# A change to a kernel

A Trainium2 kernel in Tile. Each change is traced through the code before it is run; then its result is given, and at the end why.

## The inputs

From the reference program:

~~~python
kernel_name = 'mk_conv_seq_d2_conv_nhwc256_4ca787'
~~~

The reference program's inputs, by name, type and shape:

~~~text
x: float32 [4, 64, 256, 256]
L0_conv_z: float32 [1, 256, 33]
L0_conv_Xw1: float32 [33, 64]
L0_conv_Xb1: float32 [64]
L0_conv_Xw2: float32 [64, 64]
L0_conv_Xb2: float32 [64]
L0_conv_Xw3: float32 [64, 64]
L0_conv_Xb3: float32 [64]
L0_conv_Xwo: float32 [64, 64]
L0_conv_Xfreq: float32 [1, 64]
L0_conv_Yw1: float32 [33, 64]
L0_conv_Yb1: float32 [64]
L0_conv_Yw2: float32 [64, 64]
L0_conv_Yb2: float32 [64]
L0_conv_Yw3: float32 [64, 64]
L0_conv_Yb3: float32 [64]
L0_conv_Ywo: float32 [64, 64]
L0_conv_Yfreq: float32 [1, 64]
L0_conv_bias: float32 [64]
L1_conv_weights: float32 [64, 256, 256]
L1_conv_gamma: float32 [64]
L1_conv_beta: float32 [64]
~~~

## The kernel

This version passes the check below.

~~~python
import math
from contextlib import ExitStack
import concourse.bass as bass
import concourse.tile as tile
from concourse import bass_isa, mybir
from concourse._compat import with_exitstack
F32 = mybir.dt.float32
AF = mybir.ActivationFunctionType
ALU = mybir.AluOpType
RED = bass_isa.ReduceOp
PSUM = bass.MemoryType.PSUM
DRAM = bass.MemoryType.DRAM
B, C, S = 4, 64, 256
P = 128
EMB = 33
FFT = 2 * S
GW = S + P // 2
COPIES = 4
H = P // 2
BN_EPS = 1e-5
COL = slice(0, 7, 2)
ROW0 = slice(2, 7, 2)
ROW1 = slice(0, 7, 3)
ROUND = 1.5 * 2.0**23
PI2 = 6.283185005
@with_exitstack
def conv_scores_bn_kernel(
    ctx: ExitStack,
    tc: tile.TileContext,
    xT: bass.AP,
    wl: bass.AP,
    zT: bass.AP,
    fw: bass.AP,
    fb: bass.AP,
    decay: bass.AP,
    decay0: bass.AP,
    chan: bass.AP,
    eye: bass.AP,
    out: bass.AP,
):
    nc = tc.nc
    const = ctx.enter_context(tc.tile_pool(name="const", bufs=1))
    dram = ctx.enter_context(tc.tile_pool(name="dram", bufs=1, space=DRAM))
    ld = ctx.enter_context(tc.tile_pool(name="ld", bufs=3))
    wk = ctx.enter_context(tc.tile_pool(name="wk", bufs=2))
    sm = ctx.enter_context(tc.tile_pool(name="sm", bufs=3))
    xts, ws, hs = {}, {}, {}
    def load_xt(c, v, n):
        if not n:
            xts[c, v] = ld.tile([P, 4, S], F32, tag=f"xt{v}", name=f"xt_{c}_{v}", bufs=4)
        part = bass.ts(n, 2)
        nc.sync.dma_start(xts[c, v][:, part], xT[c, v, :, part])
    PARTS = ((0, 0), (1, 0), (0, 1), (1, 1))
    def load_w(c):
        w = ld.tile([P, 10, H], F32, tag="w", name=f"w_{c}", bufs=2)
        nc.sync.dma_start(w, wl[c])
        ws[c] = w
    ctx.enter_context(tc.manual_schedule())
    zT_sb = const.tile([EMB, S], F32, name="zT_sb")
    nc.sync.dma_start(zT_sb, zT)
    fw_sb = const.tile([P, 4, P], F32, name="fw_sb")
    nc.scalar.dma_start(fw_sb[:EMB, 0, :], fw[:EMB, 0, :])
    fb_sb = const.tile([P, 4], F32, name="fb_sb")
    nc.sync.dma_start(fb_sb, fb)
    nc.scalar.dma_start(fw_sb[:, 1:, :], fw[:, 1:, :])
    eps = const.tile([P, 1], F32, name="eps")
    nc.vector.memset(eps, BN_EPS)
    ones = const.tile([P, H], F32, name="ones")
    nc.vector.memset(ones, 1.0)
    each = const.tile([P, 2, P], F32, name="each")
    nc.vector.memset(each[:, 0], -1.0 / (B * S * S))
    nc.vector.memset(each[:, 1], 1.0 / (B * S * S))
    warm = const.tile([P, 1], F32, name="warm")
    nc.scalar.activation(warm, eps, AF.Sin)
    decay0_sb = const.tile([P, 2, S], F32, name="decay0_sb")
    nc.sync.dma_start(decay0_sb, decay0)
    decay_sb = const.tile([P, S], F32, name="decay_sb")
    nc.sync.dma_start(decay_sb, decay)
    for part in PARTS:
        load_xt(0, *part)
    eye_sb = const.tile([P, P], F32, name="eye_sb")
    nc.sync.dma_start(eye_sb, eye)
    chan_sb = const.tile([P, 3, C], F32, name="chan_sb")
    nc.sync.dma_start(chan_sb.rearrange("p a c -> p (a c)"), chan.to_broadcast([P, 3 * C]))
    load_w(0)
    for part in PARTS:
        load_xt(1, *part)
    g_sb = const.tile([P, GW], F32, name="g_sb")
    nc.vector.memset(g_sb[:, S:], 0.0)
    g0_sb = const.tile([P, 2, GW], F32, name="g0_sb")
    nc.vector.memset(g0_sb[:, :, S:], 0.0)
    turns = const.tile([P, 1], F32, name="turns")
    g_dram = dram.tile([COPIES, C, 2, GW], F32, name="g_dram")
    hs[0] = ld.tile([P, 2, GW], F32, tag="toep", name="toep_0")
    with tc.tile_pool(name="fps", bufs=4, space=PSUM) as fps:
        nc.vector.tensor_scalar(turns, fb_sb[:, 3:4], 1.0 / (2.0 * math.pi), None, ALU.mult)
        halves = [zT_sb[:, bass.ts(n, P)] for n in range(2)]
        for layer in range(3):
            for n in range(2):
                rhs = halves[n]
                K = rhs.shape[0]
                ph = fps.tile([P, P], F32, tag="ph", name=f"ph_{layer}_{n}")
                nc.tensor.matmul(ph, lhsT=fw_sb[:K, layer, :], rhs=rhs, start=True, stop=True)
                a = wk.tile([P, P], F32, tag="fa", name=f"fa_{layer}_{n}")
                nc.vector.tensor_scalar(
                    a, ph, fb_sb[:, layer : layer + 1], turns, ALU.add, ALU.mult
                )
                k = wk.tile([P, P], F32, tag="fk", name=f"fk_{layer}_{n}")
                nc.vector.tensor_scalar(k, a, ROUND, None, ALU.add)
                nc.vector.scalar_tensor_tensor(a, k, ROUND, a, ALU.subtract, ALU.subtract)
                h = wk.tile([P, P], F32, tag="fh", name=f"fh_{layer}_{n}", bufs=4)
                nc.scalar.activation(h, a, AF.Sin, scale=-PI2)
                halves[n] = h
        for a in (1, 0):
            ph = fps.tile([P, S], F32, tag="ph0", name=f"ph0_{a}", bufs=3)
            for n in range(2):
                weights = fw_sb[:, 3, a * C : a * C + 1].to_broadcast([P, P])
                nc.tensor.matmul(
                    ph[:, bass.ts(n, P)], lhsT=weights, rhs=halves[n], start=True, stop=True
                )
            nc.vector.tensor_tensor(g0_sb[:, a, :S], ph, decay0_sb[:, a], ALU.mult)
            for n in range(2):
                row = g0_sb[H * n : H * n + 1, a, 32 * n :]
                src = bass.AP(row.tensor, row.offset, [row.ap[0], [1, 32], [1, S]])
                queue = nc.scalar if n else nc.sync
                queue.dma_start(hs[0][bass.ts(n, 32), a, :S], src)
        ph = fps.tile([P, S], F32, tag="ph0", name="ph_out", bufs=3)
        for n in range(2):
            nc.tensor.matmul(
                ph[:, bass.ts(n, P)], lhsT=fw_sb[:, 3, :], rhs=halves[n], start=True, stop=True
            )
        nc.vector.tensor_tensor(g_sb[:, :S], ph, decay_sb, ALU.mult)
        for a in (1, 0):
            nc.vector.tensor_copy(hs[0][H:, a, :S], hs[0][:H, a, :S])
        for n in range(3):
            idle = fps.tile([P, 3, P], F32, tag="idle", name=f"idle_{n}", bufs=1)
            nc.tensor.matmul(idle, lhsT=fw_sb[:, 3, :], rhs=fw_sb[:, 1:, :], start=True, stop=True)
    for a in (1, 0):
        queue = nc.scalar if a else nc.sync
        queue.dma_start(
            g_dram[:, :, a, :].rearrange("n c g -> c n g"),
            g_sb[bass.ts(a, C), None, :].to_broadcast([C, COPIES, GW]),
        )
    gam = const.tile([P, C], F32, name="gam")
    nc.vector.tensor_scalar(gam, chan_sb[:, 1, :], -0.5, None, ALU.mult)
    def load_h(c, n):
        if not n:
            hs[c] = ld.tile([P, 2, GW], F32, tag="toep", name=f"toep_{c}")
        src = bass.AP(
            g_dram.tensor, g_dram.offset + c * 2 * GW + 16 * n,
            [[4 + C * 2 * GW, COPIES], [1, 4], [1, GW + S]],
        )
        rows = hs[c][bass.ts(n, 16)].rearrange("p a r -> p (a r)")
        nc.sync.dma_start(rows[:, : GW + S], src)
    def copy_h(c):
        toep = hs[c]
        nc.scalar.copy(toep[H:, :, :S], toep[:H, :, :S])
    ps = ctx.enter_context(tc.tile_pool(name="ps", bufs=8, space=PSUM))
    st8, zs = {}, {}
    def conv_z(c, m):
        toep = hs[c]
        p1 = [ps.tile([P, 2, S], F32, tag="ps", name=f"p1_{c}_{m}_{u}") for u in range(2)]
        for k in range(2):
            for i in range(4):
                for t in range(4):
                    u, v = t % 2, t // 2
                    rows = bass.ts(u, H)
                    nc.tensor.matmul(
                        p1[u][bass.ts(v, H), k, : S - H * i],
                        lhsT=xts[c, v][rows, i, bass.ts(2 * m + k, H)],
                        rhs=toep[rows, 1, H * i : S], start=(i == 0), stop=(i == 3),
                    )
        return p1
    def copy_z(c, m, p1):
        for u in range(2):
            nc.scalar.copy(zs[c][:, u, bass.ts(m, 2), :], p1[u][:, :, ::-1])
    def conv_x0(c, z, parts=range(2)):
        xt = [xts[c, v] for v in range(2)]
        toep, x0 = hs[c], st8[c][0]
        for m in parts:
            p2 = [ps.tile([P, 2, S], F32, tag="ps", name=f"p2_{c}_{m}_{v}") for v in range(2)]
            for i in range(2):
                for k in range(4):
                    for t in range(4):
                        v, u = t % 2, t // 2
                        rows = bass.ts(v, H)
                        nc.tensor.matmul(
                            p2[v][bass.ts(u, H), i, : S - H * k],
                            lhsT=z[rows, u, k, bass.ts(2 * m + i, H)],
                            rhs=toep[rows, 0, H * k : S], start=(k == 0), stop=(k == 3),
                        )
            for v in range(2):
                part = bass.ts(m, 2)
                nc.vector.scalar_tensor_tensor(
                    x0[:, v, part], xt[v][:, part], chan_sb[:, 0, c : c + 1],
                    p2[v][:, :, ::-1], ALU.mult, ALU.add,
                )
    def begin(c):
        x0 = wk.tile([P, 2, 4, S], F32, tag="x0", name=f"x0_{c}", bufs=5)
        red0 = sm.tile([P, B, 2], F32, tag="red0", name=f"red0_{c}")
        sp = wk.tile([P, B, S], F32, tag="sp", name=f"sp_{c}")
        pr = wk.tile([P, B, S], F32, tag="pr", name=f"pr_{c}")
        rd = wk.tile([P, B, S], F32, tag="rd", name=f"rd_{c}")
        st8[c] = (x0, red0, sp, pr, rd)
    banks = []
    def gram(c, v, weighed=True, between=None):
        xb = st8[c][0].rearrange("p v i (t s) -> p v i t s", s=H)
        gs = [ps.tile([P, 8, H], F32, tag="ps", name=f"g_{c}_{v}_{u}") for u in range(2)]
        for places in (
            ((0, slice(0, 3), slice(0, 5, 2)), (1, slice(1, 4), slice(2, 7, 2))),
            ((2, slice(2, 4), slice(3, 7, 3)), (3, slice(0, 4, 3), slice(0, 4, 3))),
        ):
            for i in range(4):
                for n in range(4):
                    u, h = n % 2, n // 2
                    rows = bass.ts(u, H)
                    m, t, o = places[h]
                    nc.tensor.matmul(
                        gs[u][bass.ts(h, H), o, :],
                        lhsT=xb[rows, v, i, m, :], rhs=xb[rows, v, i, t, :],
                        start=(i == 0), stop=(i == 3),
                    )
                if between and i == 1:
                    between()
                    between = None
        if not weighed:
            banks.extend(gs)
            return
        for u in range(2):
            weigh(c, 2 * v + u, gs[u])
        if c < BY_PE:
            for u in range(2):
                spread(c, 2 * v + u)
    def weigh(c, b, g, rows_last=True):
        _, red0, _, pr, _ = st8[c]
        w = ws[c]
        def products():
            nc.vector.scalar_tensor_tensor(
                pr[:, b].rearrange("p (t s) -> p t s", s=H), g[:, COL, :], 1.0 / math.sqrt(S),
                w[:, 6:10, :], ALU.mult, ALU.mult,
            )
        if not rows_last:
            products()
        for n, part in enumerate((ROW0, ROW1)):
            junk = wk.tile([P, 3, H], F32, tag="junk", name=f"junk_{c}_{b}_{n}")
            nc.vector.scalar_tensor_tensor(
                junk, g[:, part, :], 1.0 / math.sqrt(S), w[:, 3 * n : 3 * n + 3, :],
                ALU.mult, ALU.mult, accum_out=red0[:, b, n : n + 1],
            )
        if rows_last:
            products()
    def spread(c, b):
        _, red0, sp, pr, _ = st8[c]
        for n in range(2):
            part = bass.ts(n, P)
            nc.vector.scalar_tensor_tensor(
                sp[:, b, part], eye_sb, red0[:, b, n : n + 1], pr[:, b, part],
                ALU.mult, ALU.add,
            )
    def all_sum(c):
        _, _, sp, _, rd = st8[c]
        nc.gpsimd.partition_all_reduce(
            rd.rearrange("p b s -> p (b s)"), sp.rearrange("p b s -> p (b s)"), P, RED.add
        )
    def pick_red(c):
        rd = st8[c][4].rearrange("p (v u) s -> p v u s", u=2)
        nc.scalar.copy(rd[H:, :, 0, :], rd[H:, :, 1, :])
    def add_red(c):
        x0, _, _, _, rd = st8[c]
        mom = sm.tile([P, 8], F32, tag="mom", name=f"mom_{c}")
        for v in range(2):
            nc.vector.scalar_tensor_tensor(
                x0[:, v], x0[:, v], 1.0, rd[:, 2 * v, None, :].to_broadcast([P, 4, S]),
                ALU.mult, ALU.add, accum_out=mom[:, v : v + 1],
            )
        nc.gpsimd.partition_all_reduce(mom[:, 2:4], mom[:, 0:2], P, RED.add)
        return mom
    BY_PE = C - 2
    def red_by_pe(c, v, together=True):
        _, red0, _, pr, _ = st8[c]
        rp = ps.tile([P, S], F32, tag="ps", name=f"rp_{c}_{v}")
        def of_rows(u):
            nc.tensor.matmul(
                rp[bass.ts(u, H)], lhsT=ones, rhs=pr[:, 2 * v + u], start=True, stop=False
            )
        def of_columns(u, n):
            nc.tensor.matmul(
                rp[bass.ts(u, H), bass.ts(n, P)],
                lhsT=red0[:, 2 * v + u, n : n + 1].to_broadcast([P, H]),
                rhs=eye_sb, start=False, stop=(n == 1),
            )
        if together:
            for u in range(2):
                of_rows(u)
            for n in range(2):
                for u in range(2):
                    of_columns(u, n)
        else:
            for u in range(2):
                of_rows(u)
                for n in range(2):
                    of_columns(u, n)
        return rp
    def add_red_of(c, v, rp, mom):
        x0 = st8[c][0]
        nc.vector.scalar_tensor_tensor(
            x0[:, v], x0[:, v], 1.0, rp[:, None, :].to_broadcast([P, 4, S]),
            ALU.mult, ALU.add, accum_out=mom[:, v : v + 1],
        )
    def minus_mean(mom):
        nc.scalar.activation(mom[:, 4:5], mom[:, 2:3], AF.Identity, bias=mom[:, 3:4])
        nc.scalar.activation(mom[:, 5:6], mom[:, 4:5], AF.Identity, scale=-1.0 / (B * S * S))
    def squares(c, mom, v):
        sq = wk.tile([P, 4, S], F32, tag="sq", name=f"sq_{c}_{v}", bufs=1)
        nc.scalar.activation(
            sq, st8[c][0][:, v], AF.Square, bias=mom[:, 5:6], accum_out=mom[:, 6 + v : 7 + v]
        )
    def sum_squares(c, mom):
        tot = sm.tile([P, 3], F32, tag="tot", name=f"tot_{c}")
        nc.gpsimd.partition_all_reduce(tot[:, 0:2], mom[:, 6:8], P, RED.add)
        return tot
    def root(c, tot):
        n = 1.0 / (B * S * S)
        nc.scalar.activation(tot[:, 2:3], tot[:, 0:1], AF.Identity, bias=tot[:, 1:2])
        r = sm.tile([P, 1], F32, tag="r", name=f"r_{c}")
        nc.scalar.activation(r, tot[:, 2:3], AF.Sqrt, bias=eps, scale=n)
        v = sm.tile([P, 1], F32, tag="v", name=f"v_{c}")
        nc.scalar.activation(v, tot[:, 2:3], AF.Identity, bias=eps, scale=n)
        return v, r
    def newton(c, v, r):
        nc.vector.reciprocal(r, r)
        u = sm.tile([P, 1], F32, tag="u", name=f"u_{c}")
        nc.vector.tensor_scalar(u, v, r, r, ALU.mult, ALU.mult)
        nc.vector.tensor_scalar(u, u, -3.0, r, ALU.add, ALU.mult)
        return u
    def scale_shift(c, mom, v, r):
        return scale_shift_of(c, mom, newton(c, v, r))
    def scale_shift_of(c, mom, u):
        g = sm.tile([P, 1], F32, tag="g", name=f"g_{c}")
        nc.vector.tensor_scalar(g, u, gam[:, c : c + 1], None, ALU.mult)
        sh = sm.tile([P, 1], F32, tag="sh", name=f"sh_{c}")
        nc.vector.tensor_scalar(
            sh, g, mom[:, 5:6], chan_sb[:, 2, c : c + 1], ALU.mult, ALU.add
        )
        return g, sh
    def finish(c, g, sh, v, n, vector=False, queue=nc.sync):
        part = bass.ts(n, 2)
        o = wk.tile([P, 2, S], F32, tag="o", name=f"o_{c}_{v}_{n}", bufs=8)
        y = st8[c][0][:, v, part]
        if vector:
            nc.vector.tensor_scalar(o, y, g, sh, ALU.mult, ALU.add)
        else:
            nc.scalar.activation(o, y, AF.Identity, bias=sh, scale=g)
        queue.dma_start(out[c, v, n], o)
    N1 = 1.0 / (B * S * S)
    def sum_first(mom):
        nc.gpsimd.partition_all_reduce(mom[:, 2:3], mom[:, 0:1], P, RED.add)
    def first_mean(mom):
        nc.scalar.activation(mom[:, 5:6], mom[:, 2:3], AF.Identity, scale=-2.0 * N1)
    def sum_second(c, mom):
        sums = sm.tile([P, 8], F32, tag="sums", name=f"sums_{c}", bufs=2)
        nc.gpsimd.partition_all_reduce(sums[:, 1:2], mom[:, 1:2], P, RED.add)
        return sums
    def drift(mom, sums):
        d, dd = sums[:, 4:5], sums[:, 5:6]
        nc.vector.tensor_scalar(d, sums[:, 1:2], mom[:, 2:3], N1, ALU.subtract, ALU.mult)
        nc.vector.tensor_scalar(dd, d, d, -BN_EPS, ALU.mult, ALU.add)
    def root_of_rest(c, mom, sums):
        e = sums[:, 6:7]
        nc.scalar.activation(
            mom[:, 5:6], sums[:, 4:5], AF.Identity, bias=mom[:, 5:6], scale=-1.0
        )
        nc.scalar.activation(e, sums[:, 5:6], AF.Identity, scale=-1.0)
        nc.scalar.activation(sums[:, 7:8], sums[:, 2:3], AF.Identity, bias=sums[:, 3:4])
        v = sm.tile([P, 1], F32, tag="v", name=f"v_{c}")
        nc.scalar.activation(v, sums[:, 7:8], AF.Identity, bias=e, scale=N1)
        return square_root(c, v)
    def square_root(c, v):
        r = sm.tile([P, 1], F32, tag="r", name=f"r_{c}")
        nc.scalar.activation(r, v, AF.Sqrt)
        return v, r
    def sum_of(c, name, cols):
        total = ps.tile([P, 1], F32, tag="ps", name=f"{name}_{c}")
        for n, (sign, col) in enumerate(cols):
            nc.tensor.matmul(
                total, lhsT=each[:, sign], rhs=col, start=(n == 0), stop=(n == len(cols) - 1)
            )
        return total
    def last_part(c, rp, mom, n):
        part = bass.ts(n, 2)
        x0 = st8[c][0]
        nc.vector.scalar_tensor_tensor(
            x0[:, 1, part], x0[:, 1, part], 1.0, rp[:, None, :].to_broadcast([P, 2, S]),
            ALU.mult, ALU.add, accum_out=mom[:, n : n + 1],
        )
    def last_squares(c, mom, n):
        part = bass.ts(n, 2)
        sq = wk.tile([P, 4, S], F32, tag="sq", name=f"sq_{c}_1_{n}", bufs=1)
        nc.scalar.activation(
            sq[:, part], st8[c][0][:, 1, part], AF.Square, bias=mom[:, 5:6],
            accum_out=mom[:, 2 + n : 3 + n],
        )
    def last_channels(c):
        p, q, f, e = c - 1, c - 2, c - 3, c - 4
        begin(p)
        copy_h(c)
        conv_x0(p, zs.pop(p))
        load_w(c)
        minus_mean(moms[f])
        squares(f, moms[f], 0)
        squares(f, moms[f], 1)
        tot = sum_squares(f, moms[f])
        fins[e] = (e, *scale_shift(e, moms[e], *scales[e]))
        for n in range(2):
            finish(*fins[e], 0, n)
        begin_z(c)
        copy_z(c, 0, conv_z(c, 0))
        scales[f] = root(f, tot)
        copy_z(c, 1, conv_z(c, 1))
        pick_red(q)
        for n in range(2):
            finish(*fins[e], 1, n)
        fins[f] = (f, *scale_shift(f, moms[f], *scales[f]))
        moms[q] = add_red(q)
        gram(p, 0)
        begin(c)
        minus_mean(moms[q])
        squares(q, moms[q], 0)
        squares(q, moms[q], 1)
        tot = sum_squares(q, moms[q])
        finish(*fins[f], 0, 0)
        conv_x0(c, zs.pop(c))
        mom_p = sm.tile([P, 8], F32, tag="mom", name=f"mom_{p}")
        add_red_of(p, 0, red_by_pe(p, 0), mom_p)
        sum_first(mom_p)
        scales[q] = root(q, tot)
        finish(*fins[f], 0, 1)
        u_q = newton(q, *scales[q])
        first_mean(mom_p)
        squares(p, mom_p, 0)
        for n in range(2):
            finish(*fins[f], 1, n)
        gram(p, 1)
        fins[q] = (q, *scale_shift_of(q, moms[q], u_q))
        gram(c, 0, weighed=False)
        rp = red_by_pe(p, 1)
        for u in range(2):
            weigh(c, u, banks.pop(0))
        add_red_of(p, 1, rp, mom_p)
        sums_p = sum_second(p, mom_p)
        for v in range(2):
            for n in range(2):
                finish(*fins[q], v, n)
        squares(p, mom_p, 1)
        nc.gpsimd.partition_all_reduce(sums_p[:, 2:4], mom_p[:, 6:8], P, RED.add)
        rps = []
        gram(c, 1, weighed=False, between=lambda: rps.append(red_by_pe(c, 0)))
        mom = sm.tile([P, 8], F32, tag="mom", name=f"mom_{c}")
        add_red_of(c, 0, rps[0], mom)
        sum_first(mom)
        drift(mom_p, sums_p)
        scales[p] = root_of_rest(p, mom_p, sums_p)
        first_mean(mom)
        for u in range(2):
            weigh(c, 2 + u, banks.pop(0), rows_last=False)
        none = ps.tile([P, S], F32, tag="ps", name="none")
        for n in range(2):
            nc.tensor.matmul(none[:H], lhsT=ones, rhs=each, start=True, stop=True)
        rp = red_by_pe(c, 1, together=False)
        last = sm.tile([P, 8], F32, tag="last", name=f"last_{c}", bufs=1)
        nc.scalar.copy(last[:, 5:6], mom[:, 5:6])
        squares(c, mom, 0)
        u_p = newton(p, *scales[p])
        for n in range(2):
            last_part(c, rp, last, n)
            last_squares(c, last, n)
        d_c = sum_of(c, "d", [(0, mom[:, 0:1]), (1, last[:, 0:1]), (1, last[:, 1:2])])
        s_c = sum_of(c, "s", [(1, mom[:, 6:7]), (1, last[:, 2:3]), (1, last[:, 3:4])])
        fins[p] = (p, *scale_shift_of(p, mom_p, u_p))
        finish(*fins[p], 0, 0, vector=True)
        d, dd = last[:, 6:7], last[:, 7:8]
        nc.vector.tensor_scalar(d, d_c, 1.0, None, ALU.mult)
        nc.vector.tensor_scalar(dd, d, d, -BN_EPS, ALU.mult, ALU.add)
        v_c = sm.tile([P, 1], F32, tag="v", name=f"v_{c}")
        nc.vector.tensor_scalar(v_c, s_c, dd, None, ALU.subtract)
        nc.vector.tensor_scalar(mom[:, 5:6], mom[:, 5:6], d, None, ALU.subtract)
        finish(*fins[p], 0, 1)
        scales[c] = square_root(c, v_c)
        fins[c] = (c, *scale_shift(c, mom, *scales[c]))
        for n in range(2):
            finish(*fins[p], 1, n)
        finish(*fins[c], 0, 0, vector=True)
        finish(*fins[c], 1, 0)
        finish(*fins[c], 0, 1, vector=True)
        finish(*fins[c], 1, 1, queue=nc.scalar)
    for n in range(4):
        load_h(1, n)
    for part in PARTS:
        load_xt(2, *part)
    def begin_z(c):
        zs[c] = wk.tile([P, 2, 4, S], F32, tag="z", name=f"z_{c}")
    begin_z(0)
    for u in range(2):
        copy_z(0, u, conv_z(0, u))
    moms, scales, fins = {}, {}, {}
    def parts_of(c, place):
        e, f = c - 4, c - 3
        parts = [[(e, 0, 1)], [(e, 1, 0)], [(e, 1, 1)], [(f, 0, 0)], []]
        if c >= C - 4:
            parts[4] = [(f, 0, 1)]
        if c == C - 3:
            parts[0] = []
            parts[4] += [(f, 1, 0), (f, 1, 1)]
        for i, v, n in parts[place]:
            if i >= 0:
                finish(*fins[i], v, n)
    for c in range(C - 2):
        p, q, f = c - 1, c - 2, c - 3
        begin(c)
        copy_h(c + 1)
        parts_of(c, 0)
        if c + 2 < C and c:
            load_xt(c + 2, 1, 1)
        load_h(c + 2, 0)
        conv_x0(c, zs.pop(c))
        if q >= 0:
            minus_mean(moms[q])
            squares(q, moms[q], 0)
        parts_of(c, 1)
        if c + 3 < C:
            load_xt(c + 3, 0, 0)
        load_h(c + 2, 1)
        if q >= 0:
            squares(q, moms[q], 1)
            tot = sum_squares(q, moms[q])
        if f >= 0:
            fins[f] = (f, *scale_shift(f, moms.pop(f), *scales.pop(f)))
        begin_z(c + 1)
        copy_z(c + 1, 0, conv_z(c + 1, 0))
        parts_of(c, 2)
        load_h(c + 2, 2)
        if c + 3 < C:
            load_xt(c + 3, 1, 0)
        load_w(c + 1)
        load_h(c + 2, 3)
        copy_z(c + 1, 1, conv_z(c + 1, 1))
        if p >= 0:
            pick_red(p)
        parts_of(c, 3)
        if c + 3 < C:
            load_xt(c + 3, 0, 1)
        if q >= 0:
            scales[q] = root(q, tot)
        parts_of(c, 4)
        gram(c, 0)
        if p >= 0:
            moms[p] = add_red(p)
        gram(c, 1)
        if c < BY_PE:
            all_sum(c)
    last_channels(C - 1)
def kernel(**inputs):
    import numpy as np
    import concourse.bacc as bacc
    from concourse.bass_utils import run_bass_kernel_spmd
    a = {k: np.asarray(v) for k, v in inputs.items()}
    t = np.linspace(0.0, 1.0, S).astype(np.float32)
    low, high = math.log(0.01) / 1.5, math.log(0.01) / 0.3
    deltas = np.abs(np.linspace(low, high, C)).astype(np.float32)
    dec = np.exp(-(deltas[:, None] * t[None])).astype(np.float32)
    decay = np.concatenate([dec, dec / np.float32(FFT)], 0)
    fw = np.zeros((P, 4, P), np.float32)
    fb = np.zeros((P, 4), np.float32)
    for i, n in enumerate("XY"):
        lo, hi = i * C, (i + 1) * C
        fw[:EMB, 0, lo:hi] = a[f"L0_conv_{n}w1"]
        fw[lo:hi, 1, lo:hi] = a[f"L0_conv_{n}w2"]
        fw[lo:hi, 2, lo:hi] = a[f"L0_conv_{n}w3"]
        fw[lo:hi, 3, lo:hi] = a[f"L0_conv_{n}wo"]
        for j, b in enumerate(("b1", "b2", "b3")):
            fb[lo:hi, j] = a[f"L0_conv_{n}{b}"]
        fb[lo:hi, 3] = a[f"L0_conv_{n}freq"][0]
    xo = a["x"].reshape(2, 2, C, S, 4, H)
    w = a["L1_conv_weights"].reshape(C, 4, H, 4, H).transpose(0, 1, 3, 2, 4)
    wt = w.transpose(0, 2, 1, 4, 3)
    wl = np.zeros((C, 2, H, 10, H), np.float32)
    for h, blocks in enumerate((
        [w[:, 0, 1], w[:, 0, 2], None, None, w[:, 2, 2], w[:, 2, 3],
         wt[:, 0, 0], wt[:, 0, 1], wt[:, 0, 2], wt[:, 2, 3]],
        [None, w[:, 1, 2], w[:, 1, 3], w[:, 3, 0], w[:, 3, 3], None,
         wt[:, 3, 0], wt[:, 1, 1], wt[:, 1, 2], wt[:, 1, 3]],
    )):
        for n, block in enumerate(blocks):
            if block is not None:
                wl[:, h, :, n] = block
    wl = wl.reshape(C, P, 10, H)
    arrays = {
        "xT": xo.transpose(2, 1, 0, 5, 4, 3).reshape(C, 2, P, 4, S),
        "wl": wl,
        "zT": a["L0_conv_z"][0, ::-1].T,
        "fw": fw,
        "fb": fb,
        "decay": decay[:, ::-1],
        "decay0": np.broadcast_to(decay[::C, ::-1], (P, 2, S)),
        "chan": np.concatenate(
            [a["L0_conv_bias"], a["L1_conv_gamma"], a["L1_conv_beta"]]
        )[None],
        "eye": np.eye(P, dtype=np.float32),
    }
    arrays = {f"in_{k}": np.ascontiguousarray(v) for k, v in arrays.items()}
    nc = bacc.Bacc("TRN2", target_bir_lowering=False, num_devices=1)
    args = [
        nc.dram_tensor(k, v.shape, mybir.dt.from_np(v.dtype), kind="ExternalInput").ap()
        for k, v in arrays.items()
    ]
    o = nc.dram_tensor("out", (C, 2, 2, P, 2, S), F32, kind="ExternalOutput").ap()
    with tile.TileContext(nc) as tc:
        conv_scores_bn_kernel(tc, *args, o)
    r = run_bass_kernel_spmd(nc, [arrays], core_ids=[0])
    y = r.results[0]["out"].reshape(C, 2, 2, 2, H, 2, S)
    return np.ascontiguousarray(y.transpose(3, 1, 0, 6, 2, 5, 4).reshape(B, C, S, S))
~~~

## The check

Each version is built for the chip and then run in the instruction-level simulator with its race detector on. The run must end, and the outputs must be finite and agree with the reference within bounds. A version can fail by a data race, a semaphore race, a deadlock, NaN or inf, wrong values, a read of memory that it has not written, or a refusal by the build. The simulator fills memory that was never written with NaN and refuses most reads of bytes that still belong to an earlier tile. Tile gives a tile its slot at its first write; tiles of one tag take their slots in the order in which the code first writes them, while other ready work may be reordered; a deadlock over slots is found when the kernel is built.

## Change 1, to the kernel above

~~~diff
--- before.py
+++ after.py
@@ -29,7 +29,7 @@
     tc: tile.TileContext,
     xT: bass.AP,
     wl: bass.AP,
-    zT: bass.AP,
+    zw: bass.AP,
     fw: bass.AP,
     fb: bass.AP,
     decay: bass.AP,
@@ -56,20 +56,18 @@
         nc.sync.dma_start(w, wl[c])
         ws[c] = w
     ctx.enter_context(tc.manual_schedule())
-    zT_sb = const.tile([EMB, S], F32, name="zT_sb")
-    nc.sync.dma_start(zT_sb, zT)
-    fw_sb = const.tile([P, 4, P], F32, name="fw_sb")
-    nc.scalar.dma_start(fw_sb[:EMB, 0, :], fw[:EMB, 0, :])
+    zw_sb = const.tile([P, P + S], F32, name="zw_sb")
+    nc.sync.dma_start(zw_sb[:EMB], zw[:EMB])
     fb_sb = const.tile([P, 4], F32, name="fb_sb")
-    nc.sync.dma_start(fb_sb, fb)
-    nc.scalar.dma_start(fw_sb[:, 1:, :], fw[:, 1:, :])
+    nc.scalar.dma_start(fb_sb, fb)
+    fw_sb = const.tile([P, 3, P], F32, name="fw_sb")
+    nc.scalar.dma_start(fw_sb, fw)
     eps = const.tile([P, 1], F32, name="eps")
     nc.vector.memset(eps, BN_EPS)
     ones = const.tile([P, H], F32, name="ones")
     nc.vector.memset(ones, 1.0)
-    each = const.tile([P, 2, P], F32, name="each")
-    nc.vector.memset(each[:, 0], -1.0 / (B * S * S))
-    nc.vector.memset(each[:, 1], 1.0 / (B * S * S))
+    each = const.tile([P, P], F32, name="each")
+    nc.vector.memset(each, 1.0 / (B * S * S))
     warm = const.tile([P, 1], F32, name="warm")
     nc.scalar.activation(warm, eps, AF.Sin)
     decay0_sb = const.tile([P, 2, S], F32, name="decay0_sb")
@@ -94,13 +92,13 @@
     hs[0] = ld.tile([P, 2, GW], F32, tag="toep", name="toep_0")
     with tc.tile_pool(name="fps", bufs=4, space=PSUM) as fps:
         nc.vector.tensor_scalar(turns, fb_sb[:, 3:4], 1.0 / (2.0 * math.pi), None, ALU.mult)
-        halves = [zT_sb[:, bass.ts(n, P)] for n in range(2)]
+        halves = [zw_sb[:EMB, bass.ts(1 + n, P)] for n in range(2)]
         for layer in range(3):
             for n in range(2):
                 rhs = halves[n]
-                K = rhs.shape[0]
+                weights = fw_sb[:, layer - 1, :] if layer else zw_sb[:EMB, :P]
                 ph = fps.tile([P, P], F32, tag="ph", name=f"ph_{layer}_{n}")
-                nc.tensor.matmul(ph, lhsT=fw_sb[:K, layer, :], rhs=rhs, start=True, stop=True)
+                nc.tensor.matmul(ph, lhsT=weights, rhs=rhs, start=True, stop=True)
                 a = wk.tile([P, P], F32, tag="fa", name=f"fa_{layer}_{n}")
                 nc.vector.tensor_scalar(
                     a, ph, fb_sb[:, layer : layer + 1], turns, ALU.add, ALU.mult
@@ -114,7 +112,7 @@
         for a in (1, 0):
             ph = fps.tile([P, S], F32, tag="ph0", name=f"ph0_{a}", bufs=3)
             for n in range(2):
-                weights = fw_sb[:, 3, a * C : a * C + 1].to_broadcast([P, P])
+                weights = fw_sb[:, 2, a * C : a * C + 1].to_broadcast([P, P])
                 nc.tensor.matmul(
                     ph[:, bass.ts(n, P)], lhsT=weights, rhs=halves[n], start=True, stop=True
                 )
@@ -127,14 +125,14 @@
         ph = fps.tile([P, S], F32, tag="ph0", name="ph_out", bufs=3)
         for n in range(2):
             nc.tensor.matmul(
-                ph[:, bass.ts(n, P)], lhsT=fw_sb[:, 3, :], rhs=halves[n], start=True, stop=True
+                ph[:, bass.ts(n, P)], lhsT=fw_sb[:, 2, :], rhs=halves[n], start=True, stop=True
             )
         nc.vector.tensor_tensor(g_sb[:, :S], ph, decay_sb, ALU.mult)
         for a in (1, 0):
             nc.vector.tensor_copy(hs[0][H:, a, :S], hs[0][:H, a, :S])
-        for n in range(3):
+        for n in range(2):
             idle = fps.tile([P, 3, P], F32, tag="idle", name=f"idle_{n}", bufs=1)
-            nc.tensor.matmul(idle, lhsT=fw_sb[:, 3, :], rhs=fw_sb[:, 1:, :], start=True, stop=True)
+            nc.tensor.matmul(idle, lhsT=fw_sb[:, 2, :], rhs=fw_sb, start=True, stop=True)
     for a in (1, 0):
         queue = nc.scalar if a else nc.sync
         queue.dma_start(
@@ -175,8 +173,10 @@
         for u in range(2):
             nc.scalar.copy(zs[c][:, u, bass.ts(m, 2), :], p1[u][:, :, ::-1])
     def conv_x0(c, z, parts=range(2)):
-        xt = [xts[c, v] for v in range(2)]
-        toep, x0 = hs[c], st8[c][0]
+        toep = hs[c]
+        if not c:
+            first_x0(z)
+            return
         for m in parts:
             p2 = [ps.tile([P, 2, S], F32, tag="ps", name=f"p2_{c}_{m}_{v}") for v in range(2)]
             for i in range(2):
@@ -189,12 +189,35 @@
                             lhsT=z[rows, u, k, bass.ts(2 * m + i, H)],
                             rhs=toep[rows, 0, H * k : S], start=(k == 0), stop=(k == 3),
                         )
-            for v in range(2):
-                part = bass.ts(m, 2)
-                nc.vector.scalar_tensor_tensor(
-                    x0[:, v, part], xt[v][:, part], chan_sb[:, 0, c : c + 1],
-                    p2[v][:, :, ::-1], ALU.mult, ALU.add,
-                )
+            add_bias(c, m, p2)
+    def add_bias(c, m, p2):
+        for v in range(2):
+            part = bass.ts(m, 2)
+            nc.vector.scalar_tensor_tensor(
+                st8[c][0][:, v, part], xts[c, v][:, part], chan_sb[:, 0, c : c + 1],
+                p2[v][:, :, ::-1], ALU.mult, ALU.add,
+            )
+    def first_x0(z):
+        toep = hs[0]
+        p2 = [
+            [ps.tile([P, 2, S], F32, tag="ps", name=f"p2_0_{m}_{v}") for v in range(2)]
+            for m in range(2)
+        ]
+        for half in range(2):
+            for m in range(2):
+                for i in range(2):
+                    for k in range(2 * half, 2 * half + 2):
+                        for t in range(4):
+                            v, u = t % 2, t // 2
+                            rows = bass.ts(v, H)
+                            nc.tensor.matmul(
+                                p2[m][v][bass.ts(u, H), i, : S - H * k],
+                                lhsT=z[rows, u, k, bass.ts(2 * m + i, H)],
+                                rhs=toep[rows, 0, H * k : S],
+                                start=(i == 0 and k == 0), stop=(i == 1 and k == 3),
+                            )
+                if half:
+                    add_bias(0, m, p2[m])
     def begin(c):
         x0 = wk.tile([P, 2, 4, S], F32, tag="x0", name=f"x0_{c}", bufs=5)
         red0 = sm.tile([P, B, 2], F32, tag="red0", name=f"red0_{c}")
@@ -203,7 +226,7 @@
         rd = wk.tile([P, B, S], F32, tag="rd", name=f"rd_{c}")
         st8[c] = (x0, red0, sp, pr, rd)
     banks = []
-    def gram(c, v, weighed=True, between=None):
+    def gram(c, v, weighed=True):
         xb = st8[c][0].rearrange("p v i (t s) -> p v i t s", s=H)
         gs = [ps.tile([P, 8, H], F32, tag="ps", name=f"g_{c}_{v}_{u}") for u in range(2)]
         for places in (
@@ -220,9 +243,6 @@
                         lhsT=xb[rows, v, i, m, :], rhs=xb[rows, v, i, t, :],
                         start=(i == 0), stop=(i == 3),
                     )
-                if between and i == 1:
-                    between()
-                    between = None
         if not weighed:
             banks.extend(gs)
             return
@@ -257,14 +277,16 @@
                 sp[:, b, part], eye_sb, red0[:, b, n : n + 1], pr[:, b, part],
                 ALU.mult, ALU.add,
             )
-    def all_sum(c):
+    def all_sum(c, part=slice(0, B)):
         _, _, sp, _, rd = st8[c]
         nc.gpsimd.partition_all_reduce(
-            rd.rearrange("p b s -> p (b s)"), sp.rearrange("p b s -> p (b s)"), P, RED.add
-        )
-    def pick_red(c):
+            rd[:, part].rearrange("p b s -> p (b s)"), sp[:, part].rearrange("p b s -> p (b s)"),
+            P, RED.add,
+        )
+    def pick_red(c, v=None):
         rd = st8[c][4].rearrange("p (v u) s -> p v u s", u=2)
-        nc.scalar.copy(rd[H:, :, 0, :], rd[H:, :, 1, :])
+        pairs = slice(0, 2) if v is None else v
+        nc.scalar.copy(rd[H:, pairs, 0, :], rd[H:, pairs, 1, :])
     def add_red(c):
         x0, _, _, _, rd = st8[c]
         mom = sm.tile([P, 8], F32, tag="mom", name=f"mom_{c}")
@@ -335,12 +357,12 @@
         return u
     def scale_shift(c, mom, v, r):
         return scale_shift_of(c, mom, newton(c, v, r))
-    def scale_shift_of(c, mom, u):
+    def scale_shift_of(c, mom, u, m=5):
         g = sm.tile([P, 1], F32, tag="g", name=f"g_{c}")
         nc.vector.tensor_scalar(g, u, gam[:, c : c + 1], None, ALU.mult)
         sh = sm.tile([P, 1], F32, tag="sh", name=f"sh_{c}")
         nc.vector.tensor_scalar(
-            sh, g, mom[:, 5:6], chan_sb[:, 2, c : c + 1], ALU.mult, ALU.add
+            sh, g, mom[:, m : m + 1], chan_sb[:, 2, c : c + 1], ALU.mult, ALU.add
         )
         return g, sh
     def finish(c, g, sh, v, n, vector=False, queue=nc.sync):
@@ -381,118 +403,124 @@
         return v, r
     def sum_of(c, name, cols):
         total = ps.tile([P, 1], F32, tag="ps", name=f"{name}_{c}")
-        for n, (sign, col) in enumerate(cols):
+        for n, col in enumerate(cols):
             nc.tensor.matmul(
-                total, lhsT=each[:, sign], rhs=col, start=(n == 0), stop=(n == len(cols) - 1)
+                total, lhsT=each, rhs=col, start=(n == 0), stop=(n == len(cols) - 1)
             )
         return total
-    def last_part(c, rp, mom, n):
+    def idle():
+        none = ps.tile([P, P], F32, tag="ps", name="none")
+        for n in range(2):
+            nc.tensor.matmul(none, lhsT=each, rhs=each, start=True, stop=True)
+    def last_part(c, rp, mom, last, n):
         part = bass.ts(n, 2)
         x0 = st8[c][0]
         nc.vector.scalar_tensor_tensor(
-            x0[:, 1, part], x0[:, 1, part], 1.0, rp[:, None, :].to_broadcast([P, 2, S]),
-            ALU.mult, ALU.add, accum_out=mom[:, n : n + 1],
-        )
-    def last_squares(c, mom, n):
-        part = bass.ts(n, 2)
-        sq = wk.tile([P, 4, S], F32, tag="sq", name=f"sq_{c}_1_{n}", bufs=1)
-        nc.scalar.activation(
-            sq[:, part], st8[c][0][:, 1, part], AF.Square, bias=mom[:, 5:6],
-            accum_out=mom[:, 2 + n : 3 + n],
+            x0[:, 1, part], x0[:, 1, part], mom[:, 5:6], rp[:, None, :].to_broadcast([P, 2, S]),
+            ALU.add, ALU.add, accum_out=last[:, n : n + 1],
+        )
+    def last_squares(c, last):
+        sq = wk.tile([P, 4, S], F32, tag="sq", name=f"sq_{c}_1", bufs=1)
+        y = st8[c][0][:, 1]
+        nc.scalar.activation(sq[:, :2], y[:, :2], AF.Square, accum_out=last[:, 2:3])
+        nc.vector.scalar_tensor_tensor(
+            sq[:, 2:], y[:, 2:], 1.0, y[:, 2:], ALU.mult, ALU.mult, accum_out=last[:, 3:4],
         )
     def last_channels(c):
         p, q, f, e = c - 1, c - 2, c - 3, c - 4
         begin(p)
-        copy_h(c)
+        minus_mean(moms[f])
+        pick_red(q, 0)
+        squares(f, moms[f], 0)
         conv_x0(p, zs.pop(p))
         load_w(c)
-        minus_mean(moms[f])
-        squares(f, moms[f], 0)
-        squares(f, moms[f], 1)
-        tot = sum_squares(f, moms[f])
-        fins[e] = (e, *scale_shift(e, moms[e], *scales[e]))
-        for n in range(2):
-            finish(*fins[e], 0, n)
         begin_z(c)
         copy_z(c, 0, conv_z(c, 0))
-        scales[f] = root(f, tot)
+        squares(f, moms[f], 1)
+        tot_f = sum_squares(f, moms[f])
         copy_z(c, 1, conv_z(c, 1))
-        pick_red(q)
+        mom_q = sm.tile([P, 8], F32, tag="mom", name=f"mom_{q}")
+        add_red_of(q, 0, st8[q][4][:, 0], mom_q)
+        fins[e] = (e, *scale_shift(e, moms[e], *scales[e]))
+        pick_red(q, 1)
+        scales[f] = root(f, tot_f)
+        add_red_of(q, 1, st8[q][4][:, 2], mom_q)
+        nc.gpsimd.partition_all_reduce(mom_q[:, 2:4], mom_q[:, 0:2], P, RED.add)
+        for n in range(2):
+            finish(*fins[e], 0, n)
+        minus_mean(mom_q)
         for n in range(2):
             finish(*fins[e], 1, n)
+        squares(q, mom_q, 0)
+        gram(p, 0)
         fins[f] = (f, *scale_shift(f, moms[f], *scales[f]))
-        moms[q] = add_red(q)
-        gram(p, 0)
+        finish(*fins[f], 0, 0)
+        squares(q, mom_q, 1)
+        tot_q = sum_squares(q, mom_q)
+        gram(p, 1)
+        finish(*fins[f], 0, 1)
+        scales[q] = root(q, tot_q)
+        for n in range(2):
+            finish(*fins[f], 1, n)
         begin(c)
-        minus_mean(moms[q])
-        squares(q, moms[q], 0)
-        squares(q, moms[q], 1)
-        tot = sum_squares(q, moms[q])
-        finish(*fins[f], 0, 0)
         conv_x0(c, zs.pop(c))
         mom_p = sm.tile([P, 8], F32, tag="mom", name=f"mom_{p}")
-        add_red_of(p, 0, red_by_pe(p, 0), mom_p)
+        rps = [red_by_pe(p, v) for v in range(2)]
+        add_red_of(p, 0, rps[0], mom_p)
         sum_first(mom_p)
-        scales[q] = root(q, tot)
-        finish(*fins[f], 0, 1)
-        u_q = newton(q, *scales[q])
         first_mean(mom_p)
-        squares(p, mom_p, 0)
-        for n in range(2):
-            finish(*fins[f], 1, n)
-        gram(p, 1)
-        fins[q] = (q, *scale_shift_of(q, moms[q], u_q))
+        add_red_of(p, 1, rps[1], mom_p)
+        sums_p = sum_second(p, mom_p)
+        for v in range(2):
+            squares(p, mom_p, v)
+        nc.gpsimd.partition_all_reduce(sums_p[:, 2:4], mom_p[:, 6:8], P, RED.add)
+        fins[q] = (q, *scale_shift(q, mom_q, *scales[q]))
+        for n in range(2):
+            finish(*fins[q], 0, n)
         gram(c, 0, weighed=False)
-        rp = red_by_pe(p, 1)
         for u in range(2):
             weigh(c, u, banks.pop(0))
-        add_red_of(p, 1, rp, mom_p)
-        sums_p = sum_second(p, mom_p)
-        for v in range(2):
-            for n in range(2):
-                finish(*fins[q], v, n)
-        squares(p, mom_p, 1)
-        nc.gpsimd.partition_all_reduce(sums_p[:, 2:4], mom_p[:, 6:8], P, RED.add)
-        rps = []
-        gram(c, 1, weighed=False, between=lambda: rps.append(red_by_pe(c, 0)))
-        mom = sm.tile([P, 8], F32, tag="mom", name=f"mom_{c}")
-        add_red_of(c, 0, rps[0], mom)
-        sum_first(mom)
         drift(mom_p, sums_p)
         scales[p] = root_of_rest(p, mom_p, sums_p)
+        for n in range(2):
+            finish(*fins[q], 1, n)
+        gram(c, 1, weighed=False)
+        idle()
+        mom = sm.tile([P, 8], F32, tag="mom", name=f"mom_{c}")
+        rp = red_by_pe(c, 0)
+        weigh(c, 2, banks.pop(0), rows_last=False)
+        add_red_of(c, 0, rp, mom)
+        sum_first(mom)
         first_mean(mom)
-        for u in range(2):
-            weigh(c, 2 + u, banks.pop(0), rows_last=False)
-        none = ps.tile([P, S], F32, tag="ps", name="none")
-        for n in range(2):
-            nc.tensor.matmul(none[:H], lhsT=ones, rhs=each, start=True, stop=True)
+        weigh(c, 3, banks.pop(0), rows_last=False)
         rp = red_by_pe(c, 1, together=False)
-        last = sm.tile([P, 8], F32, tag="last", name=f"last_{c}", bufs=1)
-        nc.scalar.copy(last[:, 5:6], mom[:, 5:6])
         squares(c, mom, 0)
         u_p = newton(p, *scales[p])
-        for n in range(2):
-            last_part(c, rp, last, n)
-            last_squares(c, last, n)
-        d_c = sum_of(c, "d", [(0, mom[:, 0:1]), (1, last[:, 0:1]), (1, last[:, 1:2])])
-        s_c = sum_of(c, "s", [(1, mom[:, 6:7]), (1, last[:, 2:3]), (1, last[:, 3:4])])
+        last = sm.tile([P, 8], F32, tag="last", name=f"last_{c}", bufs=1)
+        for n in range(2):
+            last_part(c, rp, mom, last, n)
+        last_squares(c, last)
         fins[p] = (p, *scale_shift_of(p, mom_p, u_p))
+        d_c = sum_of(c, "d", [last[:, n : n + 1] for n in range(2)])
+        s_c = sum_of(c, "s", [mom[:, 6:7], last[:, 3:4], last[:, 2:3]])
         finish(*fins[p], 0, 0, vector=True)
-        d, dd = last[:, 6:7], last[:, 7:8]
-        nc.vector.tensor_scalar(d, d_c, 1.0, None, ALU.mult)
+        finish(*fins[p], 0, 1)
+        d, dd, m = last[:, 4:5], last[:, 5:6], last[:, 6:7]
+        nc.vector.tensor_scalar(d, d_c, -1.0, None, ALU.mult)
         nc.vector.tensor_scalar(dd, d, d, -BN_EPS, ALU.mult, ALU.add)
         v_c = sm.tile([P, 1], F32, tag="v", name=f"v_{c}")
         nc.vector.tensor_scalar(v_c, s_c, dd, None, ALU.subtract)
-        nc.vector.tensor_scalar(mom[:, 5:6], mom[:, 5:6], d, None, ALU.subtract)
-        finish(*fins[p], 0, 1)
+        nc.vector.tensor_scalar(m, d, mom[:, 5:6], None, ALU.add)
         scales[c] = square_root(c, v_c)
-        fins[c] = (c, *scale_shift(c, mom, *scales[c]))
-        for n in range(2):
-            finish(*fins[p], 1, n)
-        finish(*fins[c], 0, 0, vector=True)
-        finish(*fins[c], 1, 0)
-        finish(*fins[c], 0, 1, vector=True)
-        finish(*fins[c], 1, 1, queue=nc.scalar)
+        finish(*fins[p], 1, 0)
+        g, sh = scale_shift_of(c, last, newton(c, *scales[c]), 6)
+        sh1 = last[:, 7:8]
+        nc.scalar.activation(sh1, g, AF.Identity, scale=d, bias=chan_sb[:, 2, c : c + 1])
+        finish(c, g, sh, 0, 0, vector=True)
+        finish(c, g, sh1, 1, 0)
+        finish(*fins[p], 1, 1, vector=True)
+        finish(c, g, sh, 0, 1, vector=True)
+        finish(c, g, sh1, 1, 1, queue=nc.scalar)
     for n in range(4):
         load_h(1, n)
     for part in PARTS:
@@ -553,11 +581,12 @@
             scales[q] = root(q, tot)
         parts_of(c, 4)
         gram(c, 0)
+        if c == C - 3:
+            all_sum(c, slice(0, 2))
         if p >= 0:
             moms[p] = add_red(p)
         gram(c, 1)
-        if c < BY_PE:
-            all_sum(c)
+        all_sum(c, slice(2 if c == C - 3 else 0, B))
     last_channels(C - 1)
 def kernel(**inputs):
     import numpy as np
@@ -569,14 +598,16 @@
     deltas = np.abs(np.linspace(low, high, C)).astype(np.float32)
     dec = np.exp(-(deltas[:, None] * t[None])).astype(np.float32)
     decay = np.concatenate([dec, dec / np.float32(FFT)], 0)
-    fw = np.zeros((P, 4, P), np.float32)
+    zw = np.zeros((P, P + S), np.float32)
+    zw[:EMB, P:] = a["L0_conv_z"][0, ::-1].T
+    fw = np.zeros((P, 3, P), np.float32)
     fb = np.zeros((P, 4), np.float32)
     for i, n in enumerate("XY"):
         lo, hi = i * C, (i + 1) * C
-        fw[:EMB, 0, lo:hi] = a[f"L0_conv_{n}w1"]
-        fw[lo:hi, 1, lo:hi] = a[f"L0_conv_{n}w2"]
-        fw[lo:hi, 2, lo:hi] = a[f"L0_conv_{n}w3"]
-        fw[lo:hi, 3, lo:hi] = a[f"L0_conv_{n}wo"]
+        zw[:EMB, lo:hi] = a[f"L0_conv_{n}w1"]
+        fw[lo:hi, 0, lo:hi] = a[f"L0_conv_{n}w2"]
+        fw[lo:hi, 1, lo:hi] = a[f"L0_conv_{n}w3"]
+        fw[lo:hi, 2, lo:hi] = a[f"L0_conv_{n}wo"]
         for j, b in enumerate(("b1", "b2", "b3")):
             fb[lo:hi, j] = a[f"L0_conv_{n}{b}"]
         fb[lo:hi, 3] = a[f"L0_conv_{n}freq"][0]
@@ -597,7 +628,7 @@
     arrays = {
         "xT": xo.transpose(2, 1, 0, 5, 4, 3).reshape(C, 2, P, 4, S),
         "wl": wl,
-        "zT": a["L0_conv_z"][0, ::-1].T,
+        "zw": zw,
         "fw": fw,
         "fb": fb,
         "decay": decay[:, ::-1],
~~~

### Trace

1. The diff in order.
- Input `zT` becomes `zw` [128, 384]. `zw_sb` is loaded on rows `:EMB`, `fb_sb` and `fw_sb` move to the scalar queue, and `fw_sb` shrinks to [P, 3, P].
- `each` becomes one [P, P] plane.
- The filter layers take `zw_sb[:EMB, :P]` or `fw_sb[:, layer - 1]`; output weights use index 2; two idle matmuls replace three.
- `conv_x0` splits off `add_bias` and `first_x0` (channel 0, four `ps` banks, one start per bank half).
- `gram` loses `between`; `all_sum` takes a slice; `pick_red` takes `v`.
- `scale_shift_of` takes a column `m`; `sum_of` loses signs; a function `idle` appears.
- `last_part` and `last_squares` are rewritten, `last_channels` is reordered, and the main loop splits `all_sum` at c = 61.
- The host code builds `zw` and the three-plane `fw`.

2. Inputs. Dictionary order is xT, wl, zw, fw, fb, decay, decay0, chan, eye, which matches the parameter order. `zw[:EMB, P:]` takes the 33 × 256 transpose and `zw[:EMB, lo:hi]` the first weights. `halves` reads `bass.ts(1 + n, P)`, columns 128–255 and 256–383, rows 0–32 only, all covered by the load. Layer 0 contracts 33 rows; layers 1 and 2 use planes 0 and 1 with 128 rows. The output plane is 2, where the host puts `wo`. The idle matmul has 3 × 128 = 384 columns, within one bank. SBUF shrinks on balance. This closes.

3. `first_x0`. Can a single start per bank corrupt two column groups? For m = 0, v = 0, u = 0, the instruction i = 0, k = 0 starts, writing columns 0–255 and clearing bits in the whole bank for the quadrants of that u. Then i = 0, k = 1 adds on 192 columns. Then i = 1, k = 0 has no start, but its columns 256–511 have clear bits, so it overwrites; k = 1 adds. In the second half k = 2, 3 add to both groups. The Trainium skill's PSUM page names this idiom: `first_mm` only on the first matmul issued there, with disjoint columns. The other u occupies other quadrants. Row tile v always writes bank `p2[m][v]`, so two row tiles never share a bank. Banks: four `p1` tiles plus four `p2` tiles make 8. Half 0 reads z planes 0 and 1, half 1 planes 2 and 3, all copied beforehand. This closes.

4. Split `all_sum` at c = 61. `gram(61, 0)` spreads b = 0, 1, and slice(0, 2) reduces those; after `gram(61, 1)` slice(2, 4) reduces the rest. For c < 61 the slice is 0..4. `pick_red(61, 0)` copies within the first pair and `pick_red(61, 1)` within the second. Both are closed by Tile's dependencies.

5. State entering `last_channels(63)`: p = 62, q = 61, f = 60, e = 59. `moms` holds 59 and 60, `scales` holds 59, and `zs` holds 62. The new code uses `moms[f]`, `moms[e]`, `scales[e]` and `zs.pop(p)`, all present.

6. What did the reordered head drop? The old head reads `begin(p)`, `copy_h(c)`, `conv_x0(p, ...)`. The new one reads `begin(p)`, `minus_mean(moms[f])`, `pick_red(q, 0)`, `squares(f, moms[f], 0)`, `conv_x0(p, ...)`, `load_w(c)`, `begin_z(c)`, `copy_z(c, 0, conv_z(c, 0))`. The removed line `copy_h(c)` has no added counterpart in the hunk. Is the copy made elsewhere? The loop calls `copy_h(c + 1)` for c = 0..61, covering 1..62. Toeplitz 0 is filled by `tensor_copy`. Channel 63 receives no copy.

7. Who else writes the upper half of `hs[63]`? `load_h(63, n)` runs at c = 61 for n = 0..3 with `hs[c][bass.ts(n, 16)]`: partitions 0–15, 16–31, 32–47 and 48–63. Its source has 4 × 4 = 16 rows. So only partitions 0–63 are written. `load_h` and `copy_h` lie between hunks and are unchanged.

8. Who reads it? `conv_z(63, 0)` has t = 1, u = 1, rows = `bass.ts(1, H)` = 64–127, and `rhs=toep[rows, 1, H * i : S]`. The first such matmul, i = 0, reads 256 columns of partitions 64–127 of `toep_63`. Tag `toep` comes from pool `ld` with bufs=3, so 63 follows 60 in its slot, whose upper half was last written by `copy_h(60)`. Those bytes belong to the earlier tile `toep_60`, and the simulator refuses such a read. `conv_x0(63)` would read the same half through `v` = 1.

9. Does something stop the build earlier? Tag `mom` (3): `mom_61` needs 58 released (popped in c = 61), `mom_62` needs 59 (its `scale_shift` is earlier), and `mom_63` needs 60 (`fins[f]` earlier). Tag `g`: 62 needs 59, whose finishes precede. Tag `x0` (5): 63 needs 58, finished at c = 61. Tag `ps` from the final convolution: 4 `p2`, 2 `rp`, 2 + 2 gram, `none`, 2 `rp`, `d`, `s`; each ninth tile follows the last read of the tile eight before it. No slot cycle appears.

10. New operands. `last_squares` on VectorE has two SBUF inputs of the same start partition. `tensor_scalar(d, d_c, -1.0, ...)` reads one PSUM input. `activation(sh1, g, scale=d, bias=...)` takes [P, 1] pointers. `idle` writes 128 columns of one bank. All are legal.

11. Tail algebra. Half v = 1 is shifted by `mom[:, 5:6]` = −2·sum/N, the negative first-half mean. `d` is the negated drift; `v_c` = s − d² + eps; `m` = d + mom5 shifts half 0, and `d` alone shifts half 1, which is already centred. Consistent.

12. Weighing. The riskiest place is channel 63's missing upper Toeplitz half, certain on every schedule because no writer exists. It is met at the first u = 1 matmul of `conv_z(63, 0)`, before any output comparison could show wrong values. The forecast is a refused read of another tile's bytes.

Verdict before the run: it reads memory that it has not written, or goes out of bounds (chance of passing: 3 in 100).

### Result

The version read memory that it had not written, or went out of bounds.

~~~text
RuntimeError: Attempt to read data for sbuf tensor toep_63_18434 (id: 1911) accessed memory that's potentially conflicting with
  - toep_60_17537 (line 146, id: 1818)
~~~

## Trying a fix

Steps 6 to 8 found this fault. The message's `toep_63` is the tile read without an upper-half writer, and `toep_60` is the earlier occupant of the same slot under `bufs=3`. `last_channels` must again fill partitions 64 to 127 before `conv_z(c, 0)`.

~~~diff
--- before.py
+++ after.py
@@ -430,4 +430,5 @@
         p, q, f, e = c - 1, c - 2, c - 3, c - 4
         begin(p)
+        copy_h(c)
         minus_mean(moms[f])
         pick_red(q, 0)
~~~

The restored `copy_h(c)` writes columns `:S` of the upper half of `toep_63`, both planes, which is all that `conv_z` and `conv_x0` read there. Its source comes from the four `load_h` calls at c = 61, and no new tile is allocated. The remaining risk is a fault in the rewritten tail that the refused read hid; its mean and variance algebra agrees when recounted. Chance of passing: 88 in 100.

The patched version passed the check.

The run confirms that the missing upper-half copy was the only fault that this check finds in the changed kernel; the patched version was not run on a chip. The patch cures it, since `copy_h(c)` writes the missing data before `conv_z(c, 0)`. It gives up no part of the change except the removal of that line. Another place is directly after `begin_z(c)`, still ahead of the first read.

## Why change 1 failed

The deciding rule comes from the check's text: the simulator refuses most reads of bytes that still belong to an earlier tile, and this matmul's read of `toep` is one of them. Before the change, `copy_h(c)` after `begin(p)` protected these lines, since it wrote the upper half ahead of both convolutions of the last channel.

By the code, a chip would be harmed too: in both convolutions of channel 63, the half of the matmuls that reads rows 64 to 127 would use channel 60's Toeplitz rows and give wrong values (not run).

The trace in hindsight. The forecast was right, and steps 6 to 8 decided it. Step 1 is false on one point that does not bear on the fault: of the two tiles it names, only `fb_sb` moves to the scalar queue, since `fw_sb` was already loaded by `nc.scalar.dma_start` before the change. The patched version leaves the rest of the change as it was, so its pass settles, for the simulator, the doubts of steps 3, 9 and 11: the single start per bank half in `first_x0`, the slot order and the tail algebra. Step 9's tag counts covered only some tags.

To carry over. When a block is reordered, list every removed call and find its counterpart; for a tile filled in two halves, check that the last loop index still gets both writers before the first read.
